# A change to a kernel

A Trainium2 kernel in raw Bass. Each change is traced through the code before it is run; then its result is given, and at the end why.

## The inputs

From the reference program:

~~~python
kernel_name = 'mk_prb_d1_jaxref_r8_79e585'
~~~

The reference program's inputs, by name, type and shape:

~~~text
L0_attn_X: float32 [2, 1024, 128]
L0_attn_Wq: float32 [16, 128, 128]
L0_attn_bq: float32 [16, 128]
L0_attn_Wk: float32 [16, 128, 128]
L0_attn_bk: float32 [16, 128]
L0_attn_Wv: float32 [16, 128, 64]
L0_attn_bv: float32 [16, 64]
L0_attn_Wo: float32 [1024, 128]
L0_attn_bo: float32 [128]
L0_attn_gamma: float32 [128]
L0_attn_beta: float32 [128]
L0_attn_lam: float32 []
L0_ffn_alpha: float32 []
L0_ffn_w_gate: float32 [128, 8]
L0_ffn_b_gate: float32 [8]
L0_ffn_W1m: float32 [128, 512]
L0_ffn_b1m: float32 [512]
L0_ffn_W2m: float32 [512, 128]
L0_ffn_b2m: float32 [128]
L0_ffn_W1e: float32 [8, 128, 512]
L0_ffn_b1e: float32 [8, 512]
L0_ffn_W2e: float32 [8, 512, 128]
L0_ffn_b2e: float32 [8, 128]
~~~

## The kernel

This version passes the check below. Parts that the changes do not touch are left out, as marked.

~~~python
from contextlib import ExitStack
import concourse.bass as bass
from concourse import mybir
F32 = mybir.dt.float32
F32R = mybir.dt.float32r
U32 = mybir.dt.uint32
ALU = mybir.AluOpType
ACT = mybir.ActivationFunctionType
AX = mybir.AxisListType
P = 128
B, S, E = 2, 1024, 128
H, D = 16, 64
TOK = B * S
NT = TOK // P
TB = S // P
IT = B * H
STEPS = IT * TB
QB = 4
KC = S // P
HID, NEXP, TOPK = 512, 8, 2
HC = HID // P
SETS = 1 + B * TOPK
LAG = 3
BANK = 512
UNITS = B * (1 + TOPK) * HC
SET_STEPS = 3 + 2 * SETS + 4 * B
OUT_LAG = 4
SQRT_AT = 5
BODY = 2 * TB
PROJ_AT = (2, 6)
SPLIT_W_AT = 7
W_COLS = 5 * D
LN_EPS = 1e-5
OUT_SCALE = 0.2
QK_SCALE = 0.125
def build(nc, X, Wq, bq, Wk, bk, Wv, bv, Wo, bo, gamma, beta, lam,
          alpha, w_gate, b_gate, W1m, b1m, W2m, b2m, W1e, b1e, W2e, b2e, out):
    v_scratch = nc.dram_tensor("v_scratch", (NT, P, H * D), F32, kind="Internal").ap()
    gate_scratch = nc.dram_tensor("gate_scratch", (1, B * TOPK), F32, kind="Internal").ap()
    with ExitStack() as ctx:
        def sb(name, cols, dt=F32):
            return ctx.enter_context(nc.sbuf_tensor(name, [P, cols], dt))
        def sem(name):
            return ctx.enter_context(nc.semaphore(name))
        x_all = sb("x_all", NT * E)
        x3 = x_all[:, :].rearrange("p (t e) -> p t e", e=E)
        xT_hi = sb("xT_hi", TOK, F32R)
        xT_lo = sb("xT_lo", TOK, F32R)
# ... lines 49 to 52 left out
        work = sb("work", 4096)
# ... lines 54 to 58 left out
        p_mix = sb("p_mix", 4 * S)
        o_t = sb("o_t", 2 * BANK)
        ident = sb("ident", P)
        w1_raw = sb("w1_raw", SETS * HID)
        w2 = sb("w2", SETS * HC * E)
        wqk_raw = sb("wqk_raw", W_COLS)
        wqk_hi = sb("wqk_hi", W_COLS, F32R)
        wqk_lo = sb("wqk_lo", W_COLS, F32R)
# ... lines 67 to 69 left out
        b1_col = sb("b1_col", SETS * HC)
        b2_bc = sb("b2_bc", SETS * E)
        gb_bc = sb("gb_bc", 3 * E)
        small = sb("small", 256)
        top_idx = sb("top_idx", 8, U32)
        sum_x, mean_x, var_x = (small[:, i * NT:(i + 1) * NT] for i in range(3))
        std_x, rstd_x, tmp_x = (small[:, i * NT:(i + 1) * NT] for i in range(3, 6))
# ... lines 77 to 79 left out
        a_mix = small[:, 103:104]
        a_rest = small[:, 104:105]
        coef = small[:, 105:105 + SETS]
        gates = small[:, 116:120]
# ... lines 84 to 96 left out
        zero, eighth = small[:, 242:243], small[:, 243:244]
# ... lines 98 to 100 left out
        bv_bc = o_t[:, :]
        wv_raw = w1_raw[:, 0:H * D]
        wv_hi, wv_lo = k_hi[:, S:S + H * D], k_lo[:, S:S + H * D]
# ... lines 104 to 108 left out
        w1r3 = w1_raw[:, :].rearrange("p (s n) -> p s n", s=SETS)
        w24 = w2[:, :].rearrange("p (s c e) -> p s c e", s=SETS, c=HC)
        ps = ctx.enter_context(nc.psum_tensor("ps", [P, 8 * BANK], F32))
        slot = [ps[:, i * S:(i + 1) * S] for i in range(3)]
        pt_ps = ps[:, 6 * BANK:7 * BANK]
        o_ps = ps[:, 7 * BANK:8 * BANK]
        x_loaded = [sem(f"x_loaded{b}") for b in range(B)]
        small_loaded, bias_loaded = sem("small_loaded"), sem("bias_loaded")
        wv_loaded, wo_loaded, experts_loaded = sem("wv_loaded"), sem("wo_loaded"), sem("experts_loaded")
        id_ready, ln_step, sqrt_done = sem("id_ready"), sem("ln_step"), sem("sqrt_done")
        xn_ready, xt_ps, xt_hi, xt_lo = sem("xn_ready"), sem("xt_ps"), sem("xt_hi"), sem("xt_lo")
        wv_split, v_mm, v_evac = sem("wv_split"), sem("v_mm"), sem("v_evac")
        v_stored = [sem(f"v_stored{i}") for i in range(TB)]
        route, route_mm, route_act = sem("route"), sem("route_mm"), sem("route_act")
        gates_out, gates_in, set_step = sem("gates_out"), sem("gates_in"), sem("set_step")
        bias_table, bias_ready = sem("bias_table"), sem("bias_ready")
        w_loaded, w_split, proj_mm = sem("w_loaded"), sem("w_split"), sem("proj_mm")
# ... lines 126 to 136 left out
        def after(eng, s, count):
            if not isinstance(count, int) or count > 0:
                eng.wait_ge(s, count)
        def now(g, k, lag=0):
            return not isinstance(g, int) or 0 <= g * BODY + k - lag < STEPS
# ... lines 142 to 153 left out
        TILES = []
        for k in range(BODY):
            TILES += [(k, 0), (k, 1)] + [(k, "proj")] * (k % TB in PROJ_AT)
        SLOT = {tile: n % 3 for n, tile in enumerate(TILES)}
        assert len(TILES) % 3 == 0
        def slot_free(g, tile):
            n = TILES.index(tile) - 3
            g, (k, what) = (g, TILES[n]) if n >= 0 else (g - 1, TILES[n])
            if isinstance(g, int) and (g < 0 or (what == "proj" and not now(g, k, -TB))):
                return None
            if what == "proj":
                return lo_done, 2 * (2 * g + k // TB) + 3 + PROJ_AT.index(k % TB)
            return exp_done, 2 * (g * BODY + k) + what + 1
        block = ctx.enter_context(nc.Block())
        @block.sync
        def _(sp):
            xv = X.rearrange("b (t p) e -> p (b t) e", p=P)
            for b in range(B):
                sp.dma_start(x3[:, b * TB:(b + 1) * TB, :], xv[:, b * TB:(b + 1) * TB, :]).then_inc(x_loaded[b], 16)
            sp.dma_start(wv_raw.rearrange("p (h d) -> p h d", h=H), Wv.rearrange("h e d -> e h d"))\
                .then_inc(wv_loaded, 16)
            sp.dma_start(bv_bc, bv.rearrange("h d -> (h d)").partition_broadcast(P)).then_inc(bias_loaded, 16)
            for i, v in enumerate((gamma, beta, bo)):
                sp.dma_start(gb_bc[:, i * E:(i + 1) * E], v.partition_broadcast(P)).then_inc(bias_loaded, 16)
            for half in range(2):
                sp.dma_start(wo3[half * D:(half + 1) * D, :, :], Wo.rearrange("(h d) e -> d h e", d=D))\
                    .then_inc(wo_loaded, 16)
            def load_set(s_, w1, b1, w2_, b2):
                sp.dma_start(w1r3[:, s_, :], w1).then_inc(experts_loaded, 16)
                sp.dma_start(w24[:, s_, :, :], w2_.rearrange("(c p) e -> p c e", p=P)).then_inc(experts_loaded, 16)
                sp.dma_start(b1_col[:, s_ * HC:(s_ + 1) * HC], b1).then_inc(experts_loaded, 16)
                sp.dma_start(b2_bc[:, s_ * E:(s_ + 1) * E], b2.partition_broadcast(P)).then_inc(experts_loaded, 16)
            sp.wait_ge(wv_split, 2)
            load_set(0, W1m, b1m, W2m, b2m)
            def cross_q(par):
                cols = slice(par * S, (par + 1) * S)
                for part, crossed in ((q_hi, qx_hi), (q_lo, qx_lo)):
                    for half in range(2):
                        sp.dma_start(crossed[half * D:(half + 1) * D, cols].bitcast(F32),
                                     part[(1 - half) * D:(2 - half) * D, cols].bitcast(F32)).then_inc(q_crossed, 16)
            def load_v(b, h, par):
                sp.dma_start(v_h[:, par * KC * D:(par + 1) * KC * D].rearrange("p (c d) -> p c d", d=D),
                             v_scratch.rearrange("(b c) p (h d) -> b h p c d", b=B, d=D)
                             [bass.ds(b, 1), bass.ds(h, 1), :, :, :].rearrange("o u p c d -> (o u p) c d"))\
                    .then_inc(v_loaded[par], 16)
            def load_w(h):
                for col, src, cols in ((0, Wk, P), (P, Wk, D), (P + D, Wq, P)):
                    sp.dma_start(wqk_raw[:, col:col + cols],
                                 src[bass.ds(h, 1), :, 0:cols].rearrange("o e c -> (o e) c")).then_inc(w_loaded, 16)
# ... lines 203 to 213 left out
            for b in range(B):
                for c in range(TOPK):
                    e = sp.value_load(top_idx[b:b + 1, c:c + 1], min_val=0, max_val=NEXP - 1)
                    load_set(1 + TOPK * b + c, W1e[bass.ds(e, 1), :, :].rearrange("o a n -> (o a) n"),
                             b1e[bass.ds(e, 1), :, :].rearrange("o p c -> (o p) c"),
                             W2e[bass.ds(e, 1), :, :].rearrange("o n e -> (o n) e"),
                             b2e[bass.ds(e, 1), :].rearrange("o n -> (o n)"))
            sp.wait_ge(gates_out, 16)
            sp.dma_start(gates, gate_scratch.rearrange("o n -> (o n)").partition_broadcast(P))\
                .then_inc(gates_in, 16)
            for v in v_stored:
                sp.wait_ge(v, 16 * B)
            load_v(0, 0, 0)
            def prepare(b, n, par):
                h, next_h = n - b * H, (n + 2) % H if isinstance(n, int) else n + 2 - b * H
                sp.wait_ge(lo_done, 2 * n + 1)
                cross_q(par)
                after(sp, pv_done, 2 * n - 2)
                load_v(b, h, par)
                if isinstance(n, int) and n + 2 >= IT:
                    return
                sp.wait_ge(w_split, 3 * n + 6)
                load_w(next_h)
# ... lines 237 to 249 left out
        def _(pool):
# ... lines 251 to 254 left out
            pool.dma_start(wg, w_gate).then_inc(small_loaded, 16)
            pool.dma_start(bg_bc, b_gate.partition_broadcast(B)).then_inc(small_loaded, 16)
            pool.dma_start(lam_in, lam.partition_broadcast(P)).then_inc(small_loaded, 16)
            pool.dma_start(al_in, alpha.partition_broadcast(P)).then_inc(small_loaded, 16)
            pool.memset(zero, 0.0).then_inc(id_ready, 1)
            pool.memset(eighth, QK_SCALE).then_inc(id_ready, 1)
            pool.wait_ge(wv_loaded, 16)
            pool.tensor_copy(wv_hi, wv_raw).then_inc(wv_split, 1)
            pool.wait_ge(wv_split, 1)
            pool.tensor_tensor(wv_lo, wv_raw, wv_hi.bitcast(F32), ALU.subtract).then_inc(wv_split, 1)
            def split_w(n):
                pool.wait_ge(w_loaded, 48 * (n + 1))
                pool.tensor_tensor(wqk_raw[:, 3 * D:], wqk_raw[:, 3 * D:], eighth.to_broadcast([P, P]), ALU.mult)\
                    .then_inc(w_split, 1)
                after(pool, proj_mm, 2 * n)
                pool.wait_ge(w_split, 3 * n + 1)
                pool.tensor_tensor(wqk_hi[:, :], wqk_raw[:, :], zero.to_broadcast([P, W_COLS]), ALU.subtract)\
                    .then_inc(w_split, 1)
                pool.wait_ge(w_split, 3 * n + 2)
                pool.tensor_tensor(wqk_lo[:, :], wqk_raw[:, :], wqk_hi[:, :].bitcast(F32), ALU.subtract)\
                    .then_inc(w_split, 1)
            def start_y():
                pool.wait_ge(bias_loaded, 128)
                pool.tensor_copy(y3, gb_bc[:, 2 * E:3 * E].unsqueeze(1).to_broadcast([P, NT, E]))\
                    .then_inc(y_started, 1)
            bias = b2_bc[:, :].rearrange("p (s e) -> p s e", s=SETS)
            def set_weights():
                pool.wait_ge(gates_in, 16)
                pool.tensor_scalar(coef[:, 1:SETS], gates, a_rest, None, ALU.mult).then_inc(set_step, 1)
                pool.tensor_copy(coef[:, 0:1], a_mix).then_inc(set_step, 1)
                pool.wait_ge(set_step, 2)
                pool.tensor_scalar(gb_bc[:, 0:2 * E], gb_bc[:, 0:2 * E], OUT_SCALE, None, ALU.mult)\
                    .then_inc(set_step, 1)
                pool.wait_ge(experts_loaded, 64 * SETS)
                for s_ in range(SETS):
                    pool.tensor_scalar(bias[:, s_, :], bias[:, s_, :], coef[:, s_:s_ + 1], None, ALU.mult)\
                        .then_inc(set_step, 1)
            def add_biases(b):
                done = 3 + SETS + 4 * b
                first = bias[:, 1 + TOPK * b, :]
                for v in (bias[:, 2 + TOPK * b, :], bias[:, 0, :], gb_bc[:, E:2 * E]):
                    pool.wait_ge(set_step, done)
                    pool.tensor_tensor(first, first, v, ALU.add).then_inc(set_step, 1)
                    done += 1
                pool.wait_ge(set_step, done)
                xb = x3[:, b * TB:(b + 1) * TB, :]
                pool.tensor_tensor(xb, xb, first.unsqueeze(1).to_broadcast([P, TB, E]), ALU.add)\
                    .then_inc(set_step, 1)
            def scale_w2(s_):
                part = w2[:, s_ * HC * E:(s_ + 1) * HC * E]
                pool.tensor_scalar(part, part, coef[:, s_:s_ + 1], None, ALU.mult).then_inc(set_step, 1)
            pool.wait_ge(id_ready, 4)
            split_w(0)
            start_y()
            split_w(1)
            def step(g, k):
                n, km = g * BODY + k, (k - 1) % BODY
                if now(g, k, 1):
                    e1 = p_mix[:, km % 4 * S:(km % 4 + 1) * S]
                    e2 = e2_buf[:, km % 4 * S:(km % 4 + 1) * S]
                    pool.wait_ge(recip_done, 2 * n)
                    pool.tensor_scalar(e2, e2, l_inv[:, 2 * km + 1:2 * km + 2], l1_neg[:, km % 4:km % 4 + 1],
                                       ALU.mult, ALU.mult).then_inc(scaled, 1)
                    pool.wait_ge(scaled, n)
                    pool.tensor_tensor(e1, e1, e2, ALU.add).then_inc(mix_done, 1)
                if k % TB == SPLIT_W_AT and now(g, k, -2 * TB):
                    split_w(g * 2 + k // TB + 2)
                if isinstance(g, int) and g == 0:
                    if k == 6:
                        set_weights()
                    if 7 <= k < 7 + B:
                        add_biases(k - 7)
                    if 7 + B <= k < 7 + B + SETS:
                        scale_w2(k - 7 - B)
                s_ = k - TB - 1
                if isinstance(g, int) and g == STEPS // BODY - 1 and 0 <= s_ < SETS:
                    pool.wait_ge(s_ready, 2 * TB * (IT - 1))
                    pool.tensor_tensor(w1_hi[s_], w1r3[:, s_, :], zero.to_broadcast([P, HID]), ALU.subtract)\
                        .then_inc(w1_split, 1)
                    pool.wait_ge(w1_split, 2 * s_ + 1)
                    pool.tensor_tensor(w1_lo[s_], w1r3[:, s_, :], w1_hi[s_].bitcast(F32), ALU.subtract)\
                        .then_inc(w1_split, 1)
# ... lines 337 to 339 left out
        def _(pe):
            pe.wait_ge(id_ready, 2)
            def turn_x(b):
                pe.wait_ge(xn_ready, b + 1)
                for i in range(b * TB, (b + 1) * TB):
                    mm = pe.transpose(ps[:, i * P:(i + 1) * P], p_mix[:, i * E:(i + 1) * E], ident[:, :])
                    if i % 4 == 3:
                        mm.then_inc(xt_ps, 1)
            def proj(n, w, into):
                t0 = n // H * S
                pe.wait_ge(w_split, 3 * n + 3)
                for j, (wt, a) in enumerate(((wqk_hi, xT_hi), (wqk_lo, xT_hi), (wqk_hi, xT_lo))):
                    for half in range(2):
                        col = half * D if w else 3 * D
                        mm = pe.matmul(into[:, half * BANK:(half + 1) * BANK], wt[:, col:col + P],
                                       a[:, bass.ds(t0 + half * BANK, BANK)], start=j == 0, stop=j == 2)
                mm.then_inc(proj_mm, 1)
            turn_x(0)
            pe.wait_ge(xt_lo, 2)
            proj(0, 0, slot[0])
            proj(0, 1, slot[2])
            turn_x(1)
            pe.wait_ge(wv_split, 2)
            for i in range(NT):
                for hv in range(2):
# ... lines 365 to 367 left out
                        pe.wait_ge(lo_done, 2)
                    if u % 8 == 0:
                        pe.wait_ge(xt_lo, i // 4 + 1)
                    if u == 10:
                        pe.wait_ge(route, 2)
                        pe.wait_ge(small_loaded, 64)
                        pe.matmul(ps[0:B, 2 * BANK:2 * BANK + NEXP], mean_tok, wg, start=True, stop=True)\
                            .then_inc(route_mm, 1)
# ... lines 376 to 395 left out
            def turn(g, k, half):
                n = g * BODY + k - LAG
                if half == 0:
                    pe.wait_ge(mix_done, n + 1)
                after(pe, pt_evac, 2 * n + half)
                for c in range(4):
                    col = (k - LAG) % 4 * S + (half * 4 + c) * P
                    mm = pe.transpose(pt_ps[:, c * P:(c + 1) * P], p_mix[:, col:col + P], ident[:, :])
                mm.then_inc(pt_ready, 1)
# ... lines 405 to 418 left out
            def out_proj(g, kb):
                head = (g * 2 + kb // 2 - 1) % H
                pe.wait_ge(o_evac, g * (BODY // QB) + kb - 1)
                for t in range(QB):
                    col = (kb % 2) * BANK + t * P
                    mm = pe.matmul(o_ps[:, t * E:(t + 1) * E], o_t[:, col:col + P],
                                   wo_dup[:, bass.ds(head * E, E)], start=True, stop=True, skip_group_check=True)
                mm.then_inc(y_mm, 1)
            def step(g, k):
                kb, j = divmod(k, QB)
                if now(g, k):
                    if k % TB == 0:
                        pe.wait_ge(lo_done, 2 * (g * 2 + k // TB) + 2)
                        pe.wait_ge(q_crossed, 64 * (g * 2 + k // TB + 1))
                    scores(g, k, 0)
                    scores(g, k, 1)
                if now(g, k, LAG):
                    turn(g, k, 0)
                back = 1 if j == 3 else 2
                if j in (3, 0) and now(g, k - j, back * QB):
                    pv(g, kb - back, 0 if j == 3 else 4)
                    pv(g, kb - back, 2 if j == 3 else 6)
                if j == 1 and now(g, k - j, 2 * QB):
                    out_proj(g, kb)
                if k % TB in PROJ_AT and now(g, k, -TB):
                    free = slot_free(g, (k, "proj"))
                    if free:
                        pe.wait_ge(*free)
                    proj(g * 2 + k // TB + 1, PROJ_AT.index(k % TB), slot[SLOT[k, "proj"]])
                if now(g, k, LAG):
                    turn(g, k, 1)
# ... lines 450 to 461 left out
            def output_mm(u):
                b, i = divmod(u, (1 + TOPK) * HC)
                f, c = divmod(i, HC)
                pe.wait_ge(h_done, u + 1)
                if i == 0:
                    after(pe, f_out, 2 * b)
                for t in range(TB):
                    out_ps = ps[:, 6 * BANK + t * E:6 * BANK + (t + 1) * E]
                    mm = pe.matmul(out_ps, hidden[u % 4][:, t * P:(t + 1) * P],
                                   w24[:, 0 if f == 0 else TOPK * b + f, c, :],
                                   start=i == 0 and t % 4 == 0, stop=i == (1 + TOPK) * HC - 1,
                                   skip_group_check=True)
                mm.then_inc(out_mm, 1)
            def start_hidden(k):
                if k == 1:
                    pe.wait_ge(exp_done, 2 * STEPS)
                    pe.wait_ge(w1_split, 2 * SETS)
                if 1 <= k <= OUT_LAG:
                    hidden_mm(k - 1)
# ... lines 481 to 483 left out
            for u in range(OUT_LAG, UNITS + OUT_LAG):
# ... lines 485 to 488 left out
                if u == OUT_LAG:
                    pe.wait_ge(y_evac, STEPS // QB)
                    pe.wait_ge(set_step, SET_STEPS)
                if u >= OUT_LAG:
                    output_mm(u - OUT_LAG)
        @block.scalar
        def _(act):
            act.dma_start(bq_in, bq).then_inc(bias_loaded, 16)
            act.dma_start(bk_in, bk).then_inc(bias_loaded, 16)
            for half in range(2):
                act.dma_start(bkx_in[half * D:(half + 1) * D, :], bk[(1 - half) * D:(2 - half) * D, :])\
                    .then_inc(bias_loaded, 16)
            for col, src, cols in ((0, Wk, P), (P, Wk, D), (P + D, Wq, P)):
                act.dma_start(wqk_raw[:, col:col + cols], src[0, :, 0:cols]).then_inc(w_loaded, 16)
            def high_x(i):
                act.wait_ge(xt_ps, i + 1)
                act.activation(xT_hi[:, i * BANK:(i + 1) * BANK], ps[:, i * BANK:(i + 1) * BANK], ACT.Copy,
                               accum_out=rowsum[:, i:i + 1]).then_inc(xt_hi, 1)
            for b in range(B):
                act.wait_ge(ln_step, 10 * b + 6)
                act.activation(std_x[:, b * TB:(b + 1) * TB], var_x[:, b * TB:(b + 1) * TB], ACT.Sqrt)\
                    .then_inc(sqrt_done, 1)
                if b == 0:
                    high_x(0)
                    high_x(1)
            act.wait_ge(bias_loaded, 128)
            bias3 = bias_of.rearrange("p (h w) -> p h w", w=3)
            act.mul(bias3[:, :, 0], bq_in, QK_SCALE).then_inc(bias_table, 1)
            act.activation(bias3[:, :, 1], bk_in, ACT.Copy).then_inc(bias_table, 1)
            act.activation(bias3[:, :, 2], bkx_in, ACT.Copy).then_inc(bias_table, 1)
            act.wait_ge(bias_table, 3)
            def next_bias(n, par):
                act.activation(bias_now[par], bias_of[:, bass.ds(n % H * 3, 3)], ACT.Copy).then_inc(bias_ready, 1)
# ... lines 522 to 551 left out
            def evac_pt(g, k, half):
                kb, j = divmod(k - LAG, QB)
                if half == 0 and isinstance(g, int) and g * BODY + k == LAG:
                    for v in v_stored:
                        act.wait_ge(v, 16 * B)
                if half == 0 and j == 0:
                    after(act, pv_done, g * (BODY // QB) + kb - 1)
                act.wait_ge(pt_ready, 2 * (g * BODY + k - LAG) + half + 1)
                act.activation(pt4[:, kb % 2, half * 4:half * 4 + 4, j * P:(j + 1) * P],
                               pt_ps.rearrange("p (c q) -> p c q", c=4), ACT.Copy).then_inc(pt_evac, 1)
            def step(g, k):
                if now(g, k, LAG):
                    evac_pt(g, k, 0)
                if now(g, k):
                    exps(g, k, 0)
                if k % TB in PROJ_AT and now(g, k):
                    exps(g, k, 1)
                if now(g, k, LAG):
                    evac_pt(g, k, 1)
                if k % TB not in PROJ_AT and now(g, k):
                    exps(g, k, 1)
                n, par = g * 2 + k // TB + 1, (k // TB + 1) % 2
                if k % TB == 0 and now(g, k, -TB):
                    next_bias(n, par)
                if k % TB in PROJ_AT and now(g, k, -TB):
                    high_part(n, par, PROJ_AT.index(k % TB), slot[SLOT[k, "proj"]])
# ... lines 578 to 588 left out
            def start_gelu(k):
                if k == 2:
                    act.wait_ge(set_step, SET_STEPS)
                if 2 <= k <= 4:
                    gelu(k - 2)
# ... lines 594 to 596 left out
        @block.vector
        def _(dve):
            xn3 = p_mix[:, 0:2 * S].rearrange("p (t e) -> p t e", e=E)
            sq3 = work[:, 0:S].rearrange("p (t e) -> p t e", e=E)
            def inv_std(t, s, base):
                dve.reciprocal(rstd_x[:, t], std_x[:, t]).then_inc(s, 1)
                dve.wait_ge(s, base + 1)
                dve.tensor_tensor(tmp_x[:, t], rstd_x[:, t], rstd_x[:, t], ALU.mult).then_inc(s, 1)
                dve.wait_ge(s, base + 2)
                dve.scalar_tensor_tensor(out=tmp_x[:, t], in0=tmp_x[:, t], scalar=-0.5, in1=var_x[:, t],
                                         op0=ALU.mult, op1=ALU.mult).then_inc(s, 1)
                dve.wait_ge(s, base + 3)
                dve.scalar_tensor_tensor(out=rstd_x[:, t], in0=tmp_x[:, t], scalar=1.5, in1=rstd_x[:, t],
                                         op0=ALU.add, op1=ALU.mult).then_inc(s, 1)
            def low_x(i):
                dve.wait_ge(xt_hi, i + 1)
                dve.tensor_tensor(xT_lo[:, i * BANK:(i + 1) * BANK], ps[:, i * BANK:(i + 1) * BANK],
                                  xT_hi[:, i * BANK:(i + 1) * BANK].bitcast(F32), ALU.subtract).then_inc(xt_lo, 1)
            for b in range(B):
                t = slice(b * TB, (b + 1) * TB)
                o = 10 * b
                dve.wait_ge(x_loaded[b], 16)
                dve.tensor_reduce(sum_x[:, t], x3[:, t, :], AX.X, ALU.add).then_inc(ln_step, 1)
                dve.wait_ge(ln_step, o + 1)
                dve.tensor_scalar(mean_x[:, t], sum_x[:, t], 1.0 / E, None, ALU.mult).then_inc(ln_step, 1)
                dve.wait_ge(ln_step, o + 2)
                dve.tensor_tensor(xn3[:, t, :], x3[:, t, :],
                                  mean_x[:, t].unsqueeze(2).to_broadcast([P, TB, E]), ALU.subtract)\
                    .then_inc(ln_step, 1)
                dve.wait_ge(ln_step, o + 3)
                dve.tensor_tensor(sq3, xn3[:, t, :], xn3[:, t, :], ALU.mult).then_inc(ln_step, 1)
                dve.wait_ge(ln_step, o + 4)
                dve.tensor_reduce(sum_x[:, t], sq3, AX.X, ALU.add).then_inc(ln_step, 1)
                dve.wait_ge(ln_step, o + 5)
                dve.tensor_scalar(var_x[:, t], sum_x[:, t], 1.0 / E, LN_EPS, ALU.mult, ALU.add)\
                    .then_inc(ln_step, 1)
                if b == 1:
                    low_x(0)
                    low_x(1)
                dve.wait_ge(sqrt_done, b + 1)
                inv_std(t, ln_step, o + 6)
                dve.wait_ge(ln_step, o + 10)
                dve.tensor_tensor(xn3[:, t, :], xn3[:, t, :],
                                  rstd_x[:, t].unsqueeze(2).to_broadcast([P, TB, E]), ALU.mult)\
                    .then_inc(xn_ready, 1)
            def low_part(n, par, w, tile):
                dve.wait_ge(hi_done, 2 * n + 1 + w)
                if w == 0:
                    cols = slice(par * S, (par + 1) * S)
                    dve.scalar_tensor_tensor(out=q_lo[:, cols], in0=tile, scalar=bias_now[par][:, 0:1],
                                             in1=q_hi[:, cols].bitcast(F32), op0=ALU.add, op1=ALU.subtract)\
                        .then_inc(lo_done, 1)
                else:
                    for half in range(2):
                        cols = slice(par * S + half * BANK, par * S + (half + 1) * BANK)
                        lo = dve.scalar_tensor_tensor(out=k_lo[:, cols], in0=tile[:, half * BANK:(half + 1) * BANK],
                                                      scalar=bias_now[par][:, 1 + half:2 + half],
                                                      in1=k_hi[:, cols].bitcast(F32), op0=ALU.add, op1=ALU.subtract)
                    lo.then_inc(lo_done, 1)
            def evac_v(first, end):
                for u in range(first, end):
                    i, hv = divmod(u, 2)
                    bank = 4 + (u + 2) % 4
                    dve.wait_ge(v_mm, u + 1)
                    if hv == 0:
                        after(dve, v_stored[i % TB], 16 * (i // TB))
                    dve.tensor_tensor(v_st[:, i % TB, hv * BANK:(hv + 1) * BANK],
                                      ps[:, bank * BANK:(bank + 1) * BANK],
                                      bv_bc[:, hv * BANK:(hv + 1) * BANK], ALU.add).then_inc(v_evac, 1)
# ... lines 666 to 668 left out
            low_x(3)
            dve.tensor_tensor(mean_tok, rowsum[:, 0:4:2], rowsum[:, 1:4:2], ALU.add).then_inc(route, 1)
            dve.wait_ge(route, 1)
            dve.tensor_scalar(mean_tok, mean_tok, 1.0 / S, None, ALU.mult).then_inc(route, 1)
            dve.wait_ge(bias_loaded, 128)
            evac_v(0, 8)
            dve.wait_ge(route_mm, 1)
            dve.tensor_tensor(logit, ps[0:B, 2 * BANK:2 * BANK + NEXP], bg_bc, ALU.add).then_inc(route, 1)
            dve.wait_ge(route, 3)
            dve.tensor_reduce(lg_max, logit, AX.X, ALU.max, negate=True).then_inc(route, 1)
            dve.tensor_scalar(a_mix, al_in, 0.1, 1.0, ALU.max, ALU.min).then_inc(route, 1)
            evac_v(8, 16)
            dve.wait_ge(route_act, 1)
            dve.reciprocal(lg_sum, lg_sum).then_inc(route, 1)
            dve.wait_ge(route, 6)
            dve.tensor_scalar(prob, prob, lg_sum, None, ALU.mult).then_inc(route, 1)
            dve.wait_ge(route, 7)
            dve.max(top8, prob).then_inc(route, 1)
# ... lines 687 to 690 left out
            dve.reciprocal(lg_sum, lg_sum).then_inc(route, 1)
            dve.wait_ge(route, 11)
            dve.tensor_scalar(gate_w, top8[:, 0:TOPK], lg_sum, None, ALU.mult).then_inc(route, 1)
            dve.tensor_scalar(lam_neg, lam_in, -1.0, None, ALU.mult).then_inc(route, 1)
            dve.tensor_scalar(a_rest, a_mix, -1.0, 1.0, ALU.mult, ALU.add).then_inc(route, 1)
            evac_v(16, 2 * NT)
            def row_max(g, k, s):
                m = (k % 2) * 2 + s
                dve.wait_ge(s_ready, 2 * (g * BODY + k) + s + 1)
                dve.tensor_reduce(neg_max[:, m:m + 1], slot[SLOT[k, s]], AX.X, ALU.max, negate=True)\
                    .then_inc(max_done, 1)
# ... lines 702 to 713 left out
            def step(g, k):
                kb, j = divmod(k, QB)
                m, km = g * BODY + k - 1, (k - 1) % BODY
                l, r, e = (km % 4) * 2, km * 2, km % 4
                if j == 1 and now(g, k - j, 2 * QB):
                    dve.wait_ge(pv_done, g * (BODY // QB) + kb - 1)
                    dve.tensor_copy(o_t[:, (kb % 2) * BANK:(kb % 2 + 1) * BANK], o_ps).then_inc(o_evac, 1)
                if now(g, k):
                    row_max(g, k, 0)
                if now(g, k, 1):
                    dve.wait_ge(exp_done, 2 * m + 2)
                    after(dve, scaled, m - 3)
                    dve.reciprocal(l_inv[:, r:r + 2], l_sum[:, l:l + 2]).then_inc(recip_done, 1)
                    dve.tensor_scalar(l1_neg[:, e:e + 1], l_sum[:, l:l + 1], lam_neg, None, ALU.mult)\
                        .then_inc(recip_done, 1)
                if now(g, k):
                    row_max(g, k, 1)
                if j == 2 and now(g, k - j, 2 * QB):
                    add_y(g, kb)
                p = k - 1
                if p % TB in PROJ_AT and now(g, p, -TB):
                    low_part(g * 2 + p // TB + 1, (p // TB + 1) % 2, PROJ_AT.index(p % TB),
                             slot[SLOT[p, "proj"]])
# ... lines 737 to 740 left out
                def over_tokens(v):
                    return v[:, tiles].unsqueeze(2).to_broadcast([P, TB, E])
# ... lines 743 to 772 left out
            def sum_up(b):
                dve.wait_ge(lny, 17 + 3 * b)
                dve.wait_ge(out_mm, (b + 1) * UNITS // B)
                for quad in range(2):
                    bank = ps[:, (6 + quad) * BANK:(7 + quad) * BANK]
                    part = y_acc[:, (2 * b + quad) * BANK:(2 * b + quad + 1) * BANK]
                    dve.tensor_tensor(part, part, bank, ALU.add).then_inc(f_out, 1)
# ... lines 780 to 786 left out
_INS = ["L0_attn_X", "L0_attn_Wq", "L0_attn_bq", "L0_attn_Wk", "L0_attn_bk", "L0_attn_Wv", "L0_attn_bv",
# ... lines 788 to 790 left out
def kernel(**inputs):
# ... lines 792 to 796 left out
    for name in _INS:
# ... lines 798 to 804 left out
        args.append(nc.dram_tensor(f"in_{name}", a.shape, mybir.dt.from_np(a.dtype), kind="ExternalInput").ap())
    args.append(nc.dram_tensor("out", (B, S, E), F32, kind="ExternalOutput").ap())
# ... lines 807 to 810 left out
~~~

## The check

Each version is built for the chip and then run in the instruction-level simulator with its race detector on. The run must end, and the outputs must be finite and agree with the reference within bounds. A version can fail by a data race, a semaphore race, a deadlock, NaN or inf, wrong values, a read of memory that it has not written, or a refusal by the build. The simulator fills memory that was never written with NaN and refuses most reads of bytes that still belong to an earlier tile.

## Change 1, to the kernel above

~~~diff
--- before.py
+++ after.py
@@ -23,7 +23,10 @@
 LAG = 3
 BANK = 512
 UNITS = B * (1 + TOPK) * HC
-SET_STEPS = 3 + 2 * SETS + 4 * B
+SET_MAIN = 5 + B
+SET_STEPS = SET_MAIN + 1 + 2 * (SETS - 1) + B + 2 * B + (SETS - 1)
+COEF_AT, BIAS_AT, SUM_AT, ADD_AT = 20, (21, 22, 25, 26), (28, 29), (33, 36, 41, 44)
+W2_AT = (49, 50, 52, 53, 57, 58, 60, 61)
 OUT_LAG = 4
 SQRT_AT = 5
 BODY = 2 * TB
@@ -112,9 +115,10 @@
         slot = [ps[:, i * S:(i + 1) * S] for i in range(3)]
         pt_ps = ps[:, 6 * BANK:7 * BANK]
         o_ps = ps[:, 7 * BANK:8 * BANK]
-        x_loaded = [sem(f"x_loaded{b}") for b in range(B)]
-        small_loaded, bias_loaded = sem("small_loaded"), sem("bias_loaded")
+        x_loaded = [sem(f"x_loaded{i}") for i in range(3)]
+        small_loaded, bias_loaded, rows_loaded = sem("small_loaded"), sem("bias_loaded"), sem("rows_loaded")
         wv_loaded, wo_loaded, experts_loaded = sem("wv_loaded"), sem("wo_loaded"), sem("experts_loaded")
+        main_loaded = sem("main_loaded")
         id_ready, ln_step, sqrt_done = sem("id_ready"), sem("ln_step"), sem("sqrt_done")
         xn_ready, xt_ps, xt_hi, xt_lo = sem("xn_ready"), sem("xt_ps"), sem("xt_hi"), sem("xt_lo")
         wv_split, v_mm, v_evac = sem("wv_split"), sem("v_mm"), sem("v_evac")
@@ -164,27 +168,33 @@
             if what == "proj":
                 return lo_done, 2 * (2 * g + k // TB) + 3 + PROJ_AT.index(k % TB)
             return exp_done, 2 * (g * BODY + k) + what + 1
+        def xt_bank(i):
+            bank = (6, 7, 2, 3)[i]
+            return ps[:, bank * BANK:(bank + 1) * BANK]
         block = ctx.enter_context(nc.Block())
         @block.sync
         def _(sp):
             xv = X.rearrange("b (t p) e -> p (b t) e", p=P)
-            for b in range(B):
-                sp.dma_start(x3[:, b * TB:(b + 1) * TB, :], xv[:, b * TB:(b + 1) * TB, :]).then_inc(x_loaded[b], 16)
+            half_b = TB // 2
+            for part in range(2):
+                t = slice(part * half_b, (part + 1) * half_b)
+                sp.dma_start(x3[:, t, :], xv[:, t, :]).then_inc(x_loaded[part], 16)
+            sp.dma_start(x3[:, TB:NT, :], xv[:, TB:NT, :]).then_inc(x_loaded[2], 16)
             sp.dma_start(wv_raw.rearrange("p (h d) -> p h d", h=H), Wv.rearrange("h e d -> e h d"))\
                 .then_inc(wv_loaded, 16)
-            sp.dma_start(bv_bc, bv.rearrange("h d -> (h d)").partition_broadcast(P)).then_inc(bias_loaded, 16)
+            sp.dma_start(bv_bc, bv.rearrange("h d -> (h d)").partition_broadcast(P)).then_inc(rows_loaded, 16)
             for i, v in enumerate((gamma, beta, bo)):
-                sp.dma_start(gb_bc[:, i * E:(i + 1) * E], v.partition_broadcast(P)).then_inc(bias_loaded, 16)
+                sp.dma_start(gb_bc[:, i * E:(i + 1) * E], v.partition_broadcast(P)).then_inc(rows_loaded, 16)
             for half in range(2):
                 sp.dma_start(wo3[half * D:(half + 1) * D, :, :], Wo.rearrange("(h d) e -> d h e", d=D))\
                     .then_inc(wo_loaded, 16)
-            def load_set(s_, w1, b1, w2_, b2):
-                sp.dma_start(w1r3[:, s_, :], w1).then_inc(experts_loaded, 16)
-                sp.dma_start(w24[:, s_, :, :], w2_.rearrange("(c p) e -> p c e", p=P)).then_inc(experts_loaded, 16)
-                sp.dma_start(b1_col[:, s_ * HC:(s_ + 1) * HC], b1).then_inc(experts_loaded, 16)
-                sp.dma_start(b2_bc[:, s_ * E:(s_ + 1) * E], b2.partition_broadcast(P)).then_inc(experts_loaded, 16)
+            def load_set(s_, w1, b1, w2_, b2, loaded):
+                sp.dma_start(w1r3[:, s_, :], w1).then_inc(loaded, 16)
+                sp.dma_start(w24[:, s_, :, :], w2_.rearrange("(c p) e -> p c e", p=P)).then_inc(loaded, 16)
+                sp.dma_start(b1_col[:, s_ * HC:(s_ + 1) * HC], b1).then_inc(loaded, 16)
+                sp.dma_start(b2_bc[:, s_ * E:(s_ + 1) * E], b2.partition_broadcast(P)).then_inc(loaded, 16)
             sp.wait_ge(wv_split, 2)
-            load_set(0, W1m, b1m, W2m, b2m)
+            load_set(0, W1m, b1m, W2m, b2m, main_loaded)
             def cross_q(par):
                 cols = slice(par * S, (par + 1) * S)
                 for part, crossed in ((q_hi, qx_hi), (q_lo, qx_lo)):
@@ -217,7 +227,7 @@
                     load_set(1 + TOPK * b + c, W1e[bass.ds(e, 1), :, :].rearrange("o a n -> (o a) n"),
                              b1e[bass.ds(e, 1), :, :].rearrange("o p c -> (o p) c"),
                              W2e[bass.ds(e, 1), :, :].rearrange("o n e -> (o n) e"),
-                             b2e[bass.ds(e, 1), :].rearrange("o n -> (o n)"))
+                             b2e[bass.ds(e, 1), :].rearrange("o n -> (o n)"), experts_loaded)
             sp.wait_ge(gates_out, 16)
             sp.dma_start(gates, gate_scratch.rearrange("o n -> (o n)").partition_broadcast(P))\
                 .then_inc(gates_in, 16)
@@ -258,10 +268,6 @@
             pool.dma_start(al_in, alpha.partition_broadcast(P)).then_inc(small_loaded, 16)
             pool.memset(zero, 0.0).then_inc(id_ready, 1)
             pool.memset(eighth, QK_SCALE).then_inc(id_ready, 1)
-            pool.wait_ge(wv_loaded, 16)
-            pool.tensor_copy(wv_hi, wv_raw).then_inc(wv_split, 1)
-            pool.wait_ge(wv_split, 1)
-            pool.tensor_tensor(wv_lo, wv_raw, wv_hi.bitcast(F32), ALU.subtract).then_inc(wv_split, 1)
             def split_w(n):
                 pool.wait_ge(w_loaded, 48 * (n + 1))
                 pool.tensor_tensor(wqk_raw[:, 3 * D:], wqk_raw[:, 3 * D:], eighth.to_broadcast([P, P]), ALU.mult)\
@@ -274,39 +280,68 @@
                 pool.tensor_tensor(wqk_lo[:, :], wqk_raw[:, :], wqk_hi[:, :].bitcast(F32), ALU.subtract)\
                     .then_inc(w_split, 1)
             def start_y():
-                pool.wait_ge(bias_loaded, 128)
+                pool.wait_ge(rows_loaded, 64)
                 pool.tensor_copy(y3, gb_bc[:, 2 * E:3 * E].unsqueeze(1).to_broadcast([P, NT, E]))\
                     .then_inc(y_started, 1)
             bias = b2_bc[:, :].rearrange("p (s e) -> p s e", s=SETS)
-            def set_weights():
-                pool.wait_ge(gates_in, 16)
-                pool.tensor_scalar(coef[:, 1:SETS], gates, a_rest, None, ALU.mult).then_inc(set_step, 1)
+            def set_main():
+                pool.wait_ge(route, 5)
                 pool.tensor_copy(coef[:, 0:1], a_mix).then_inc(set_step, 1)
-                pool.wait_ge(set_step, 2)
                 pool.tensor_scalar(gb_bc[:, 0:2 * E], gb_bc[:, 0:2 * E], OUT_SCALE, None, ALU.mult)\
                     .then_inc(set_step, 1)
-                pool.wait_ge(experts_loaded, 64 * SETS)
-                for s_ in range(SETS):
+                pool.wait_ge(main_loaded, 64)
+                pool.wait_ge(set_step, 1)
+                pool.tensor_scalar(bias[:, 0, :], bias[:, 0, :], coef[:, 0:1], None, ALU.mult).then_inc(set_step, 1)
+                pool.tensor_scalar(w2[:, 0:HC * E], w2[:, 0:HC * E], coef[:, 0:1], None, ALU.mult)\
+                    .then_inc(set_step, 1)
+                pool.wait_ge(set_step, 3)
+                pool.tensor_tensor(bias[:, 0, :], bias[:, 0, :], gb_bc[:, E:2 * E], ALU.add).then_inc(set_step, 1)
+                pool.wait_ge(set_step, 5)
+                pool.wait_ge(xn_ready, 2 * B)
+                for b in range(B):
+                    add_row(bias[:, 0, :], b * TB, (b + 1) * TB)
+            def add_row(row, t0, t1):
+                xb = x3[:, t0:t1, :]
+                pool.tensor_tensor(xb, xb, row.unsqueeze(1).to_broadcast([P, t1 - t0, E]), ALU.add)\
+                    .then_inc(set_step, 1)
+            def set_expert(n):
+                if n == COEF_AT:
+                    pool.wait_ge(gates_in, 16)
+                    pool.wait_ge(experts_loaded, 64 * (SETS - 1))
+                    pool.wait_ge(route, 14)
+                    pool.tensor_scalar(coef[:, 1:SETS], gates, a_rest, None, ALU.mult).then_inc(set_step, 1)
+                if n in BIAS_AT:
+                    s_ = 1 + BIAS_AT.index(n)
+                    pool.wait_ge(set_step, SET_MAIN + 1)
                     pool.tensor_scalar(bias[:, s_, :], bias[:, s_, :], coef[:, s_:s_ + 1], None, ALU.mult)\
                         .then_inc(set_step, 1)
-            def add_biases(b):
-                done = 3 + SETS + 4 * b
-                first = bias[:, 1 + TOPK * b, :]
-                for v in (bias[:, 2 + TOPK * b, :], bias[:, 0, :], gb_bc[:, E:2 * E]):
-                    pool.wait_ge(set_step, done)
-                    pool.tensor_tensor(first, first, v, ALU.add).then_inc(set_step, 1)
-                    done += 1
-                pool.wait_ge(set_step, done)
-                xb = x3[:, b * TB:(b + 1) * TB, :]
-                pool.tensor_tensor(xb, xb, first.unsqueeze(1).to_broadcast([P, TB, E]), ALU.add)\
-                    .then_inc(set_step, 1)
-            def scale_w2(s_):
-                part = w2[:, s_ * HC * E:(s_ + 1) * HC * E]
-                pool.tensor_scalar(part, part, coef[:, s_:s_ + 1], None, ALU.mult).then_inc(set_step, 1)
+                if n in SUM_AT:
+                    first = 1 + TOPK * SUM_AT.index(n)
+                    pool.wait_ge(set_step, SET_MAIN + SETS)
+                    pool.tensor_tensor(bias[:, first, :], bias[:, first, :], bias[:, first + 1, :], ALU.add)\
+                        .then_inc(set_step, 1)
+                if n in ADD_AT:
+                    part = ADD_AT.index(n)
+                    pool.wait_ge(set_step, SET_MAIN + SETS + B)
+                    add_row(bias[:, 1 + TOPK * (part // 2), :], part * TB // 2, (part + 1) * TB // 2)
+                if n in W2_AT:
+                    part = W2_AT.index(n)
+                    cols = slice((2 + part) * HC * E // 2, (3 + part) * HC * E // 2)
+                    s_ = 1 + part // 2
+                    pool.tensor_scalar(w2[:, cols], w2[:, cols], coef[:, s_:s_ + 1], None, ALU.mult)\
+                        .then_inc(set_step, 1)
             pool.wait_ge(id_ready, 4)
-            split_w(0)
+            pool.wait_ge(w_loaded, 48)
+            pool.tensor_tensor(wqk_raw[:, 3 * D:], wqk_raw[:, 3 * D:], eighth.to_broadcast([P, P]), ALU.mult)\
+                .then_inc(w_split, 1)
+            pool.wait_ge(w_split, 2)
+            pool.tensor_tensor(wqk_lo[:, :], wqk_raw[:, :], wqk_hi[:, :].bitcast(F32), ALU.subtract)\
+                .then_inc(w_split, 1)
+            pool.wait_ge(wv_split, 1)
+            pool.tensor_tensor(wv_lo, wv_raw, wv_hi.bitcast(F32), ALU.subtract).then_inc(wv_split, 1)
             start_y()
             split_w(1)
+            set_main()
             def step(g, k):
                 n, km = g * BODY + k, (k - 1) % BODY
                 if now(g, k, 1):
@@ -319,13 +354,7 @@
                     pool.tensor_tensor(e1, e1, e2, ALU.add).then_inc(mix_done, 1)
                 if k % TB == SPLIT_W_AT and now(g, k, -2 * TB):
                     split_w(g * 2 + k // TB + 2)
-                if isinstance(g, int) and g == 0:
-                    if k == 6:
-                        set_weights()
-                    if 7 <= k < 7 + B:
-                        add_biases(k - 7)
-                    if 7 + B <= k < 7 + B + SETS:
-                        scale_w2(k - 7 - B)
+                set_expert(n)
                 s_ = k - TB - 1
                 if isinstance(g, int) and g == STEPS // BODY - 1 and 0 <= s_ < SETS:
                     pool.wait_ge(s_ready, 2 * TB * (IT - 1))
@@ -340,9 +369,11 @@
         def _(pe):
             pe.wait_ge(id_ready, 2)
             def turn_x(b):
-                pe.wait_ge(xn_ready, b + 1)
                 for i in range(b * TB, (b + 1) * TB):
-                    mm = pe.transpose(ps[:, i * P:(i + 1) * P], p_mix[:, i * E:(i + 1) * E], ident[:, :])
+                    if i % 4 == 0:
+                        pe.wait_ge(xn_ready, i // 4 + 1)
+                    mm = pe.transpose(xt_bank(i // 4)[:, i % 4 * P:(i % 4 + 1) * P], p_mix[:, i * E:(i + 1) * E],
+                                      ident[:, :])
                     if i % 4 == 3:
                         mm.then_inc(xt_ps, 1)
             def proj(n, w, into):
@@ -350,12 +381,13 @@
                 pe.wait_ge(w_split, 3 * n + 3)
                 for j, (wt, a) in enumerate(((wqk_hi, xT_hi), (wqk_lo, xT_hi), (wqk_hi, xT_lo))):
                     for half in range(2):
+                        if isinstance(n, int) and n == 0 and j != 1:
+                            pe.wait_ge((xt_hi, xt_hi, xt_lo)[j], half + 1)
                         col = half * D if w else 3 * D
                         mm = pe.matmul(into[:, half * BANK:(half + 1) * BANK], wt[:, col:col + P],
                                        a[:, bass.ds(t0 + half * BANK, BANK)], start=j == 0, stop=j == 2)
                 mm.then_inc(proj_mm, 1)
             turn_x(0)
-            pe.wait_ge(xt_lo, 2)
             proj(0, 0, slot[0])
             proj(0, 1, slot[2])
             turn_x(1)
@@ -368,7 +400,7 @@
                         pe.wait_ge(lo_done, 2)
                     if u % 8 == 0:
                         pe.wait_ge(xt_lo, i // 4 + 1)
-                    if u == 10:
+                    if u == 14:
                         pe.wait_ge(route, 2)
                         pe.wait_ge(small_loaded, 64)
                         pe.matmul(ps[0:B, 2 * BANK:2 * BANK + NEXP], mean_tok, wg, start=True, stop=True)\
@@ -493,25 +525,30 @@
                     output_mm(u - OUT_LAG)
         @block.scalar
         def _(act):
+            for col, src, cols in ((P + D, Wq, P), (0, Wk, P), (P, Wk, D)):
+                act.dma_start(wqk_raw[:, col:col + cols], src[0, :, 0:cols]).then_inc(w_loaded, 16)
             act.dma_start(bq_in, bq).then_inc(bias_loaded, 16)
             act.dma_start(bk_in, bk).then_inc(bias_loaded, 16)
             for half in range(2):
                 act.dma_start(bkx_in[half * D:(half + 1) * D, :], bk[(1 - half) * D:(2 - half) * D, :])\
                     .then_inc(bias_loaded, 16)
-            for col, src, cols in ((0, Wk, P), (P, Wk, D), (P + D, Wq, P)):
-                act.dma_start(wqk_raw[:, col:col + cols], src[0, :, 0:cols]).then_inc(w_loaded, 16)
+            act.wait_ge(w_split, 1)
+            act.activation(wqk_hi[:, :], wqk_raw[:, :], ACT.Copy).then_inc(w_split, 1)
             def high_x(i):
                 act.wait_ge(xt_ps, i + 1)
-                act.activation(xT_hi[:, i * BANK:(i + 1) * BANK], ps[:, i * BANK:(i + 1) * BANK], ACT.Copy,
+                act.activation(xT_hi[:, i * BANK:(i + 1) * BANK], xt_bank(i), ACT.Copy,
                                accum_out=rowsum[:, i:i + 1]).then_inc(xt_hi, 1)
-            for b in range(B):
-                act.wait_ge(ln_step, 10 * b + 6)
+            def sqrt_var(b):
+                act.wait_ge(ln_step, 7 * b + 3)
                 act.activation(std_x[:, b * TB:(b + 1) * TB], var_x[:, b * TB:(b + 1) * TB], ACT.Sqrt)\
                     .then_inc(sqrt_done, 1)
-                if b == 0:
-                    high_x(0)
-                    high_x(1)
-            act.wait_ge(bias_loaded, 128)
+            sqrt_var(0)
+            high_x(0)
+            high_x(1)
+            act.wait_ge(wv_loaded, 16)
+            act.activation(wv_hi, wv_raw, ACT.Copy).then_inc(wv_split, 1)
+            sqrt_var(1)
+            act.wait_ge(bias_loaded, 64)
             bias3 = bias_of.rearrange("p (h w) -> p h w", w=3)
             act.mul(bias3[:, :, 0], bq_in, QK_SCALE).then_inc(bias_table, 1)
             act.activation(bias3[:, :, 1], bk_in, ACT.Copy).then_inc(bias_table, 1)
@@ -597,7 +634,8 @@
         @block.vector
         def _(dve):
             xn3 = p_mix[:, 0:2 * S].rearrange("p (t e) -> p t e", e=E)
-            sq3 = work[:, 0:S].rearrange("p (t e) -> p t e", e=E)
+            parts = work[:, 0:6 * NT].rearrange("p (t v) -> p t v", v=6)
+            moments = small[:, 0:2 * NT].rearrange("p (t v) -> p t v", v=2)
             def inv_std(t, s, base):
                 dve.reciprocal(rstd_x[:, t], std_x[:, t]).then_inc(s, 1)
                 dve.wait_ge(s, base + 1)
@@ -610,35 +648,42 @@
                                          op0=ALU.add, op1=ALU.mult).then_inc(s, 1)
             def low_x(i):
                 dve.wait_ge(xt_hi, i + 1)
-                dve.tensor_tensor(xT_lo[:, i * BANK:(i + 1) * BANK], ps[:, i * BANK:(i + 1) * BANK],
+                dve.tensor_tensor(xT_lo[:, i * BANK:(i + 1) * BANK], xt_bank(i),
                                   xT_hi[:, i * BANK:(i + 1) * BANK].bitcast(F32), ALU.subtract).then_inc(xt_lo, 1)
-            for b in range(B):
-                t = slice(b * TB, (b + 1) * TB)
-                o = 10 * b
-                dve.wait_ge(x_loaded[b], 16)
-                dve.tensor_reduce(sum_x[:, t], x3[:, t, :], AX.X, ALU.add).then_inc(ln_step, 1)
-                dve.wait_ge(ln_step, o + 1)
-                dve.tensor_scalar(mean_x[:, t], sum_x[:, t], 1.0 / E, None, ALU.mult).then_inc(ln_step, 1)
-                dve.wait_ge(ln_step, o + 2)
-                dve.tensor_tensor(xn3[:, t, :], x3[:, t, :],
-                                  mean_x[:, t].unsqueeze(2).to_broadcast([P, TB, E]), ALU.subtract)\
-                    .then_inc(ln_step, 1)
-                dve.wait_ge(ln_step, o + 3)
-                dve.tensor_tensor(sq3, xn3[:, t, :], xn3[:, t, :], ALU.mult).then_inc(ln_step, 1)
-                dve.wait_ge(ln_step, o + 4)
-                dve.tensor_reduce(sum_x[:, t], sq3, AX.X, ALU.add).then_inc(ln_step, 1)
-                dve.wait_ge(ln_step, o + 5)
-                dve.tensor_scalar(var_x[:, t], sum_x[:, t], 1.0 / E, LN_EPS, ALU.mult, ALU.add)\
-                    .then_inc(ln_step, 1)
-                if b == 1:
-                    low_x(0)
-                    low_x(1)
+            def stats(t0, t1):
+                for t in range(t0, t1):
+                    last = dve.bn_stats(parts[:, t, :], x3[:, t, :])
+                return last
+            def moments_of(b):
+                dve.wait_ge(ln_step, 7 * b + 1)
+                for t in range(b * TB, (b + 1) * TB):
+                    last = dve.bn_aggr(moments[:, t, :], parts[:, t, :])
+                last.then_inc(ln_step, 1)
+                dve.wait_ge(ln_step, 7 * b + 2)
+                dve.tensor_scalar(var_x[:, b * TB:(b + 1) * TB], moments[:, b * TB:(b + 1) * TB, 1],
+                                  LN_EPS, None, ALU.add).then_inc(ln_step, 1)
+            def normalise(b):
                 dve.wait_ge(sqrt_done, b + 1)
-                inv_std(t, ln_step, o + 6)
-                dve.wait_ge(ln_step, o + 10)
-                dve.tensor_tensor(xn3[:, t, :], xn3[:, t, :],
-                                  rstd_x[:, t].unsqueeze(2).to_broadcast([P, TB, E]), ALU.mult)\
-                    .then_inc(xn_ready, 1)
+                inv_std(slice(b * TB, (b + 1) * TB), ln_step, 7 * b + 3)
+                dve.wait_ge(ln_step, 7 * b + 7)
+                for t in range(b * TB, (b + 1) * TB):
+                    norm = dve.tensor_scalar(xn3[:, t, :], x3[:, t, :], moments[:, t, 0:1], rstd_x[:, t:t + 1],
+                                             ALU.subtract, ALU.mult)
+                    if t % 4 == 3:
+                        norm.then_inc(xn_ready, 1)
+            dve.wait_ge(x_loaded[0], 16)
+            stats(0, TB // 2)
+            dve.wait_ge(x_loaded[1], 16)
+            stats(TB // 2, TB).then_inc(ln_step, 1)
+            moments_of(0)
+            normalise(0)
+            dve.wait_ge(x_loaded[2], 16)
+            stats(TB, TB + TB // 2)
+            low_x(0)
+            low_x(1)
+            stats(TB + TB // 2, NT).then_inc(ln_step, 1)
+            moments_of(1)
+            normalise(1)
             def low_part(n, par, w, tile):
                 dve.wait_ge(hi_done, 2 * n + 1 + w)
                 if w == 0:
@@ -670,14 +715,14 @@
             dve.tensor_tensor(mean_tok, rowsum[:, 0:4:2], rowsum[:, 1:4:2], ALU.add).then_inc(route, 1)
             dve.wait_ge(route, 1)
             dve.tensor_scalar(mean_tok, mean_tok, 1.0 / S, None, ALU.mult).then_inc(route, 1)
-            dve.wait_ge(bias_loaded, 128)
-            evac_v(0, 8)
+            dve.wait_ge(rows_loaded, 64)
+            evac_v(0, 12)
             dve.wait_ge(route_mm, 1)
             dve.tensor_tensor(logit, ps[0:B, 2 * BANK:2 * BANK + NEXP], bg_bc, ALU.add).then_inc(route, 1)
             dve.wait_ge(route, 3)
             dve.tensor_reduce(lg_max, logit, AX.X, ALU.max, negate=True).then_inc(route, 1)
             dve.tensor_scalar(a_mix, al_in, 0.1, 1.0, ALU.max, ALU.min).then_inc(route, 1)
-            evac_v(8, 16)
+            evac_v(12, 20)
             dve.wait_ge(route_act, 1)
             dve.reciprocal(lg_sum, lg_sum).then_inc(route, 1)
             dve.wait_ge(route, 6)
@@ -693,7 +738,7 @@
             dve.tensor_scalar(gate_w, top8[:, 0:TOPK], lg_sum, None, ALU.mult).then_inc(route, 1)
             dve.tensor_scalar(lam_neg, lam_in, -1.0, None, ALU.mult).then_inc(route, 1)
             dve.tensor_scalar(a_rest, a_mix, -1.0, 1.0, ALU.mult, ALU.add).then_inc(route, 1)
-            evac_v(16, 2 * NT)
+            evac_v(20, 2 * NT)
             def row_max(g, k, s):
                 m = (k % 2) * 2 + s
                 dve.wait_ge(s_ready, 2 * (g * BODY + k) + s + 1)
~~~

### Trace

1. Hunks in order.
 - Constants: SET_MAIN = 7; a new SET_STEPS; step tables COEF_AT to W2_AT.
 - Semaphores: x_loaded becomes three; rows_loaded and main_loaded are new.
 - `xt_bank` puts the x transposes in banks 6, 7, 2, 3.
 - SP: x arrives in three DMAs, row vectors count on rows_loaded, set 0 on main_loaded.
 - Pool: the wv_hi copy and first wqk_hi go to ScalarE; `set_main` and `set_expert` replace the three old functions.
 - PE: xn_ready counts groups of four tiles, proj(0) waits per half, the route matmul moves to u == 14.
 - ScalarE: weight DMAs go first, with w_split, wv_split and `sqrt_var` steps.
 - VectorE: bn_stats/bn_aggr replace the reductions; the evac_v ranges become 12, 20, 32.

2. DMA counts. rows_loaded gets bv, gamma, beta, bo: 4 × 16 = 64, which both waits ask for. bias_loaded keeps bq, bk and two bkx: 64, matching `act.wait_ge(bias_loaded, 64)`. main_loaded gets four DMAs, 64. experts_loaded gets 4 sets × 64 = 256 = 64 * (SETS - 1). Each total is the full increment, as the Trainium skill's page DMA: Bandwidth & Descriptors requires. Counts agree.

3. First weight split. Pool waits w_loaded 48, scales columns 192 to 319 and makes w_split 1. ScalarE waits 1, writes wqk_hi and makes 2. Pool waits 2, writes wqk_lo and makes 3. proj(0) waits 3. split_w(1) waits proj_mm 2, then 4 and 5, and ends at 6. Could two incrementers meet one wait? Each is chained behind the other, so no. A ScalarE Copy into F32R is the form xT_hi already uses.

4. wv split. ScalarE copies after `act.wait_ge(wv_loaded, 16)` and makes 1; Pool waits 1, subtracts and makes 2. ScalarE reaches the copy after high_x(1), which needs turn_x(0) only. PE waits wv_split 2 after turn_x(1). turn_x(1) needs normalise(1), sqrt_var(1) and ln_step 10, none of which needs wv_split 2. No cycle appears. SP overwrites the alias w1_raw only after wv_split 2.

5. LayerNorm counts. For b = 0: stats 1, aggr 2, var 3; inv_std with base 3 makes 4 to 7; normalise waits 7. For b = 1: 8, 9, 10, then 11 to 14. sqrt_var waits 3 and 10. `parts` takes work columns 0 to 95, inside the old sq3 range. `moments` covers small columns 0 to 31, the old sum_x and mean_x; var_x begins at 32. bn_stats writes six values and bn_aggr two, mean then variance. All operands are fp32 in SBUF. xn_ready reaches 4, one per four tiles: PE waits 1 to 4, Pool 2 * B = 4. Batch 1 low_x calls wait xt_hi 1 and 2, fed by turn_x(0).

6. PSUM. Tiles 0 and 1 go to banks 6, 7; proj(0) goes to slot[0] (banks 0, 1) and slot[2] (4, 5); tiles 2 and 3 go to 2, 3. The V matmul of u uses 4 + (u + 2) % 4, so u = 0 takes bank 6 and u = 1 takes 7. Is bank 7 free at u = 1, when u = 0 waits only xt_lo 1? proj(0) already waited `xt_lo` 2 at j = 2, half = 1, which puts low_x(1) before it. For u = 2 and 3 the printed `pe.wait_ge(lo_done, 2)` frees slot[2]; its condition line is left out.

7. Route matmul into bank 2 at u == 14. Tile 2 lies there. The wait is `route, 2`, made on VectorE after low_x(3), hence after low_x(2), and after the ScalarE reads by xt_hi. Bank reuse needs evacuation of u - 4: u = 13 needs nine evacuated, and evac_v(0, 12) supplies twelve before VectorE waits route_mm. The skill's PSUM page demands such ordering per bank × quadrant; these waits give it.

8. evac_v(12, 20) now takes u = 16 and 18 before top-k, waiting v_stored[0] and [1] ≥ 16. The stores depend on evacuations 0 to 3, already made. The issuing lines are left out; a cycle would need those stores placed behind the late route counts, which nothing printed shows.

9. set_main. Route increments: mean 1 and 2, logit 3, lg_max 4, a_mix 5; `pool.wait_ge(route, 5)` covers a_mix. set_step: coef 1, gb 2, bias 3, w2 4, bias plus beta 5, add_row 6 and 7 = SET_MAIN. Wait 1 guards coef, 3 guards gb and bias, 5 guards the row. x3 is written after xn_ready 4, so every normalise read is done. Route 5 depends on PE and VectorE work that needs no Pool step.

10. set_expert. route 14 is a_rest (reciprocal 11, gate_w 12, lam_neg 13, a_rest 14). coef makes 8 and bias steps wait 8, ending at 12. Sums wait SET_MAIN + SETS = 12 and end at 14. Row adds wait 14 and make 4. W2 makes 8. Total 7 + 1 + 4 + 2 + 4 + 8 = 26, and SET_STEPS = 7 + 1 + 8 + 2 + 4 + 4 = 26. W2 part 0 covers columns 512 to 767 with set 1; part 7 covers 2304 to 2559 with set 4. Row parts 0 to 3 cover tiles 0-3, 4-7, 8-11 and 12-15 with bias rows 1, 1, 3, 3.

11. Does set_expert ever see a symbolic n? The old guard had `isinstance(g, int)`; `set_expert(n)` has none, and the tables reach n = 61, which is g = 3. If Pool's g is symbolic at 1 to 3, the equality tests may not fire and set_step stops at 7, starving the SET_STEPS waits. The loop driver is left out (lines 142 to 153 and 337 to 339), so how many bodies are peeled is not visible. Every table entry lies below 64 = 4 * BODY, consistent with four integer bodies. This stays open and is not a finding.

12. Weighing. Every printed count, bank and alias closes. The residual hazards are the unseen loop driver, which would give a deadlock, and the unseen store order. The riskiest new access is Pool's early add into x3, closed by `pool.wait_ge(xn_ready, 2 * B)`. The forecast is that the check passes.

Verdict before the run: it passes the check (chance of passing: 66 in 100).

### Result

The version passed the check. It also gave the right result on a Trainium2 chip.

## Why change 1 passed

A near version failed with a semaphore race:

~~~text
SemaphoreRace: DVE (I-4925) waits for semaphore $100 x_loaded0 >= 16, which can be met by SP (I-52) (incremented it to 16) and also by SP (I-53) (incremented it to 32): on hardware the wait may pass after either.
~~~

From that version to this one (the hunks that bear on the fault; 5 others are left out):

~~~diff
--- before.py
+++ after.py
@@ -116,5 +116,5 @@
         pt_ps = ps[:, 6 * BANK:7 * BANK]
         o_ps = ps[:, 7 * BANK:8 * BANK]
-        x_loaded = [sem(f"x_loaded{b}") for b in range(B)]
+        x_loaded = [sem(f"x_loaded{i}") for i in range(3)]
         small_loaded, bias_loaded, rows_loaded = sem("small_loaded"), sem("bias_loaded"), sem("rows_loaded")
         wv_loaded, wo_loaded, experts_loaded = sem("wv_loaded"), sem("wo_loaded"), sem("experts_loaded")
@@ -179,6 +179,6 @@
             for part in range(2):
                 t = slice(part * half_b, (part + 1) * half_b)
-                sp.dma_start(x3[:, t, :], xv[:, t, :]).then_inc(x_loaded[0], 16)
-            sp.dma_start(x3[:, TB:NT, :], xv[:, TB:NT, :]).then_inc(x_loaded[1], 16)
+                sp.dma_start(x3[:, t, :], xv[:, t, :]).then_inc(x_loaded[part], 16)
+            sp.dma_start(x3[:, TB:NT, :], xv[:, TB:NT, :]).then_inc(x_loaded[2], 16)
             sp.dma_start(wv_raw.rearrange("p (h d) -> p h d", h=H), Wv.rearrange("h e d -> e h d"))\
                 .then_inc(wv_loaded, 16)
@@ -675,9 +674,9 @@
             dve.wait_ge(x_loaded[0], 16)
             stats(0, TB // 2)
-            dve.wait_ge(x_loaded[0], 32)
+            dve.wait_ge(x_loaded[1], 16)
             stats(TB // 2, TB).then_inc(ln_step, 1)
             moments_of(0)
             normalise(0)
-            dve.wait_ge(x_loaded[1], 16)
+            dve.wait_ge(x_loaded[2], 16)
             stats(TB, TB + TB // 2)
             low_x(0)
~~~

The easiest place to break is the split load of `x`. The first half-batch goes to `stats(0, TB // 2)` while the second half is still in flight, so VectorE's first wait must mean one particular DMA. The line that keeps it right is `sp.dma_start(x3[:, t, :], xv[:, t, :]).then_inc(x_loaded[part], 16)`, with `x_loaded` now three semaphores: each gets a single increment of 16, and VectorE waits for `x_loaded[0]`, `[1]` and `[2]` in turn before the `stats` calls that read each part.

The near version put both half-loads on `x_loaded[0]` and waited 16, then 32. Its message names that: the wait `x_loaded0 >= 16` by DVE (I-4925) can be met by SP (I-52) and also by SP (I-53).

The deciding rule is in the message (a wait that different increments can meet) and in the Trainium skill's DMA: Bandwidth & Descriptors: two DMAs in flight on one semaphore can reach a count before the earlier one has landed, so in-flight parts that are consumed separately each need their own. The five other hunks between the two versions are not printed, and the message names only `x_loaded0`. The original kernel was safe because each batch was one DMA on its own semaphore.

The trace in hindsight. No single step decided it: the forecast was right, but the `x_loaded` waits were never tested; step 1 only lists them and step 2 counts four other DMA semaphores.

Step 7 is false in "u = 13 needs nine evacuated": u - 4 is 9, and evacuations 0 to 9 are ten. Twelve still cover it.

Step 9 is false in "needs no Pool step": the route matmul follows PE's `pe.wait_ge(wv_split, 2)`, and Pool makes that second increment. Pool issues it before `set_main()`, so no cycle forms.

Steps 6, 7, 8 and 11 rested partly on left-out lines (V matmul waits, store issue, loop driver). The pass settles the doubts of 8 and 11: no deadlock.

To carry over. When one load is split into several DMAs that are in flight together and whose parts are consumed separately, check that each part increments its own semaphore. A wait for the first 16 on a shared one can be met by the later DMA.
